# Start-up rework: chunks 0 and 1 handled in half-chunk pieces, filler matmuls on TensorE, constant loads moved to the sync queue, and semaphores and PSUM banks renumbered

A Trainium2 kernel in raw Bass, reviewed for correctness before it was run.

## The reference

~~~python
import numpy as np
import jax
import jax.numpy as jnp
def _softmax(x, axis=-1):
    return jax.nn.softmax(x, axis=axis)
def _gelu(x):
    return jax.nn.gelu(x, approximate=True)
def _silu(x):
    return jax.nn.silu(x)
def _sigmoid(x):
    return jax.nn.sigmoid(x)
def _layernorm(x, axis=-1, eps=1e-05):
    m = jnp.mean(x, axis=axis, keepdims=True)
    v = jnp.var(x, axis=axis, keepdims=True)
    return (x - m) / jnp.sqrt(v + eps)
def _scatter_add(tgt, idx, src, axis=0):
    return tgt.at[idx].add(src)
def _segment_sum(src, seg, n):
    return jax.ops.segment_sum(src, seg, n)
kernel_name = 'mk_adj_resnorm_d1_adj_r2_f619af'
def setup_inputs(seed: int=0):
    np.random.seed(seed)
    _w = jnp.asarray
    def _rec_inputs():
        import jax
        import jax.numpy as jnp
        _gk = jax.random.key(seed)
        x = -0.0002928 + 1 * jax.random.normal(jax.random.fold_in(_gk, 1), (8, 1024, 128), jnp.float32)
        _w = (1.0 + jnp.arange(1024, dtype=jnp.float32)) ** (-0.5)
        _w = _w / _w.mean()
        _pij = jnp.clip(0.015625 * _w[:, None] * _w[None, :], 0.0, 1.0)
        _a = jax.random.uniform(jax.random.fold_in(_gk, 2), (8, 1024, 1024)) < _pij
        adj = _a.astype(jnp.int32)
        return (x, adj)
    x, adj = _rec_inputs()
    def _L0_gnn_setup():
        import jax, jax.numpy as jnp
        import numpy as np
        B, N, D_IN, D_OUT, R = (8, 1024, 128, 128, 4)
        key = jax.random.key(seed)
        k1, k2, k3, k4 = jax.random.split(key, 4)
        x = jax.random.normal(k1, (B, N, D_IN), dtype=jnp.float32)
        adj = jnp.zeros((1,), dtype=jnp.float32)
        relation = jax.random.randint(k2, (B, N, N), 0, R + 1, dtype=jnp.int32)
        weight = jax.random.normal(k3, (R, D_IN, D_OUT), dtype=jnp.float32) * 0.05
        bias = jax.random.normal(k4, (D_OUT,), dtype=jnp.float32) * 0.05
        return {'x': x, 'adj': adj, 'relation': relation, 'weight': weight, 'bias': bias}
    _L0_gnn_all = _L0_gnn_setup()
    _L0_gnn_in = {k: v for k, v in _L0_gnn_all.items() if k in ('adj', 'weight', 'bias')}
    del _L0_gnn_all
    return {'x': x, 'adj': adj, 'L0_gnn_adj': _L0_gnn_in['adj'], 'L0_gnn_weight': _L0_gnn_in['weight'], 'L0_gnn_bias': _L0_gnn_in['bias']}
def reference(x, adj, L0_gnn_adj, L0_gnn_weight, L0_gnn_bias):
    import jax
    import jax.numpy as jnp
    def _L0_gnn_ref(x, adj, relation, weight, bias):
        import jax, jax.numpy as jnp
        import numpy as np
        B, N, D_IN, D_OUT, R = (8, 1024, 128, 128, 4)
        rel_ids = jnp.arange(1, weight.shape[0] + 1, dtype=relation.dtype)
        masks = (relation[None] == rel_ids[:, None, None, None]).astype(x.dtype)
        h = jnp.einsum('rbnm,bmd->rbnd', masks, x)
        y = jnp.einsum('rbnd,rdo->bno', h, weight)
        return y + bias
    x = _layernorm(x + _L0_gnn_ref(x, L0_gnn_adj, adj, L0_gnn_weight, L0_gnn_bias), axis=-1)
    return x
_drawn_inputs = setup_inputs
def setup_inputs(seed=0):
    import zlib
    import numpy as np
    out = dict(_drawn_inputs(seed))
    spreads = {}
    factors = {}
    for name, (base, spread) in spreads.items():
        noise = np.random.default_rng([zlib.crc32(name.encode()), seed]).standard_normal(out[name].shape)
        drawn = base * np.exp(spread * noise) if base else spread * noise
        out[name] = jnp.asarray(drawn.astype(out[name].dtype))
    for name, factor in factors.items():
        out[name] = (out[name] * factor).astype(out[name].dtype)
    return out
~~~

## The kernel before

This version passed the check below.

~~~python
import concourse.bass as bass
from concourse import mybir
from contextlib import ExitStack
WORD = 4
CH = 4
PARTS = 3
ONE_BITS = 0x38
OTHER_BITS = 0xFFFFFFFF ^ (ONE_BITS * 0x01010101)
def relational_layer(nc, x, adj, weight, bias, out):
    fp32, bf16, fp8 = mybir.dt.float32, mybir.dt.bfloat16, mybir.dt.float8e4
    i32, u32 = mybir.dt.int32, mybir.dt.uint32
    ALU, ACT, AX = mybir.AluOpType, mybir.ActivationFunctionType, mybir.AxisListType
    B, N, D = x.shape
    R = weight.shape[0]
    P = 128
    TILES = N // P
    J = N // (WORD * P)
    O = TILES // CH
    HT = 2 * O
    UNITS = CH * B
    HALVES = 2 * B
    NADJ = 8
    NX = 5
    NMASK = 4
    NMT = 6
    NTOTAL = 3
    NBANK = 3
    NTP = 3
    NY = 2
    BANK = 512
    EPS = 1e-5
    LAST = B - 1
    x_p = x.rearrange("b (p t) d -> b p (t d)", p=P)
    out_p = out.rearrange("b (p t) d -> b p (t d)", p=P)
    adj_p = adj.rearrange("b (p c o) m -> b c p (o m)", p=P, c=CH)
    ctx = ExitStack()
    with ctx:
        def sb(name, shape, dt):
            return ctx.enter_context(nc.sbuf_tensor(name, shape, dt))
        def pb(name, shape, dt):
            return ctx.enter_context(nc.psum_tensor(name, shape, dt))
        def sem(name):
            return ctx.enter_context(nc.semaphore(name))
        adj_sb = sb("adj_sb", [P, NADJ, O * N], i32)
        mask = sb("mask", [P, NMASK, O * N], fp8)
        maskT = sb("maskT", [P, NMT, J, O, P, WORD], fp8)
        x_sb = sb("x_sb", [P, NX, TILES, D], fp32)
        x_rest = sb("x_rest", [P, 2, TILES, D], fp32)
        x_fine = sb("x_fine", [P, 2, TILES, D], bf16)
        x_bias = sb("x_bias", [P, 2, TILES, D], fp32)
        h_sb = sb("h_sb", [P, 2, HT, P], fp32)
        w_sb = sb("w_sb", [P, R, D], fp32)
        bias_sb = sb("bias_sb", [P, D], fp32)
        identity = sb("identity", [P, P], fp32)
        ones = sb("ones", [P, P], fp32)
        power = sb("power", [P, TILES], fp32)
        total = sb("total", [P, NTOTAL, TILES, D], fp32)
        stats = sb("stats", [P, 2, TILES, 6], fp32)
        mean_var = sb("mean_var", [P, 2, TILES, 2], fp32)
        var_eps = sb("var_eps", [P, 2, TILES], fp32)
        minus_mean = sb("minus_mean", [P, 2, TILES], fp32)
        scale = sb("scale", [P, 2, TILES], fp32)
        shift = sb("shift", [P, 2, TILES], fp32)
        out_sb = sb("out_sb", [P, B, TILES, D], fp32)
        h_all = out_sb[:, B - R:B]
        seen = sb("seen", [P, BANK], u32)
        above = sb("above", [P, 2], fp32)
        scratch = sb("scratch", [P, 1], fp32)
        flag = sb("flag", [1, 1], i32)
        h_ps = pb("h_ps", [P, NBANK, BANK], fp32)
        y_ps = pb("y_ps", [P, NY, HT, D], fp32)
        tp_ps = pb("tp_ps", [P, NTP, BANK], fp32)
        weights_loaded = sem("weights_loaded")
        bias_loaded = sem("bias_loaded")
        const_set = sem("const_set")
        x_loaded = [sem(f"x_loaded{s}") for s in range(NX)]
        first_loaded = [sem(f"first_loaded{o}") for o in range(O)]
        first_masked = sem("first_masked")
        first_turned = sem("first_turned")
        first_evacuated = sem("first_evacuated")
        first_collected = sem("first_collected")
        adj_loaded = [sem(f"adj_loaded{s}") for s in range(NADJ)]
        masked = sem("masked")
        turned = sem("turned")
        evacuated = sem("evacuated")
        collected = sem("collected")
        rest_made = sem("rest_made")
        x_split = sem("x_split")
        biased = sem("biased")
        multiplied = sem("multiplied")
        h_copied = sem("h_copied")
        projected = sem("projected")
        added = sem("added")
        measured = sem("measured")
        aggregated = sem("aggregated")
        var_ready = sem("var_ready")
        negated = sem("negated")
        scaled = sem("scaled")
        shifted = sem("shifted")
        normed = sem("normed")
        act_normed = sem("act_normed")
        stored = sem("stored")
        flag_step = sem("flag_step")
        flag_counted = sem("flag_counted")
        flag_ready = sem("flag_ready")
        g_loaded = sem("g_loaded")
        g_rest_made = sem("g_rest_made")
        g_split = sem("g_split")
        g_masked = sem("g_masked")
        g_turned = sem("g_turned")
        g_evacuated = sem("g_evacuated")
        g_multiplied = sem("g_multiplied")
        g_h_copied = sem("g_h_copied")
        g_projected = sem("g_projected")
        g_added = sem("g_added")
        g_measured = sem("g_measured")
        g_aggregated = sem("g_aggregated")
        g_var_ready = sem("g_var_ready")
        g_scaled = sem("g_scaled")
        g_normed = sem("g_normed")
        g_stored = sem("g_stored")
        ALL = slice(0, TILES)
        HALF = [slice(0, HT), slice(HT, TILES)]
        QUARTER = [slice(c * O, (c + 1) * O) for c in range(CH)]
        def flat(tiles):
            return tiles.rearrange("p t d -> p (t d)")
        def upper(values):
            return values.bitcast(bf16).rearrange("p t (d two) -> p t two d", two=2)[:, :, 1, :]
        def load_adj(eng, b, ch, slot, done):
            eng.dma_start(adj_sb[:, slot], adj_p[b, ch]).then_inc(done, 16)
        def load_x(eng, b, slot, done):
            eng.dma_start(flat(x_sb[:, slot]), x_p[b]).then_inc(done, 16)
        def store(eng, b, place, tiles, done):
            eng.dma_start(out_p[b][:, tiles.start * D:tiles.stop * D], flat(out_sb[:, place, tiles])).then_inc(done, 16)
        def take_rest(eng, x_slot, slot, done):
            eng.tensor_tensor(x_rest[:, slot], x_sb[:, x_slot], upper(x_sb[:, x_slot]), ALU.subtract).then_inc(done, 1)
        def take_fine(eng, slot, done):
            eng.tensor_tensor(x_fine[:, slot], x_rest[:, slot], upper(x_rest[:, slot]), ALU.subtract).then_inc(done, 1)
        def add_bias(x_slot, slot, done):
            nc.gpsimd.tensor_tensor(x_bias[:, slot], x_sb[:, x_slot],
                                    bias_sb[:, :].unsqueeze(1).to_broadcast([P, TILES, D]), ALU.add).then_inc(done, 1)
        def convert_chunk(slot, done):
            nc.scalar.activation(mask[:, slot % NMASK], adj_sb[:, slot % NADJ], ACT.Copy, saturate=False).then_inc(done, 1)
        def turn_words(slot, bank, tiles, done):
            words = mask[:, slot].bitcast(fp32).rearrange("p (o k j) -> p o j k", o=O, j=J)
            for j in range(J):
                for o in tiles:
                    place = (j * O + o) * P
                    last = nc.tensor.transpose(tp_ps[:, bank, place:place + P], words[:, o, j], identity[:, :])
            last.then_inc(done, 1)
        def evacuate(bank, place, done):
            nc.vector.tensor_copy(maskT[:, place].rearrange("k j o p e -> k (j o p e)").bitcast(u32),
                                  tp_ps[:, bank].bitcast(u32)).then_inc(done, 1)
        def evacuate_tile(bank, place, o, done):
            nc.vector.tensor_copy(maskT[:, place, :, o].rearrange("k j p e -> k j (p e)").bitcast(u32),
                                  tp_ps[:, bank].bitcast(u32).rearrange("k (j o p) -> k j o p", j=J, o=O)[:, :, o]).then_inc(done, 1)
        def part_products(part, x_slot, slot, places, bank):
            n = (places.stop - places.start) * O * P
            for t in range(TILES):
                x_t = (upper(x_sb[:, x_slot]), upper(x_rest[:, slot]), x_fine[:, slot])[part][:, t, :]
                m_t = maskT[:, places, t // WORD, :, :, t % WORD].rearrange("k c o p -> k c (o p)")
                last = nc.tensor.matmul(h_ps[:, bank, 0:n], x_t, m_t,
                                        start=(part == 0 and t == 0), stop=(part == PARTS - 1 and t == TILES - 1))
            return last
        def project(h_of, y, relations, tiles, done, by):
            for n, s in enumerate(range(tiles.start, tiles.stop)):
                for r in range(relations):
                    last = nc.tensor.matmul(y[:, n, :], h_of(r)[:, s], w_sb[:, r, :],
                                            start=(r == 0), stop=(r == relations - 1))
            last.then_inc(done, by)
        def measure_rows(slot, place, tiles, done, by):
            for s in range(tiles.start, tiles.stop):
                last = nc.vector.bn_stats(stats[:, slot, s, :], total[:, place, s, :])
            last.then_inc(done, by)
        def aggregate_rows(slot, tiles, done, by):
            for s in range(tiles.start, tiles.stop):
                last = nc.vector.bn_aggr(mean_var[:, slot, s, :], stats[:, slot, s, :])
            last.then_inc(done, by)
        def lift_variance(slot, tiles, done, by):
            nc.vector.tensor_scalar(var_eps[:, slot, tiles], mean_var[:, slot, tiles, 1], EPS, None, ALU.add).then_inc(done, by)
        def row_scales(slot, tiles, done, by):
            nc.gpsimd.tensor_tensor(scale[:, slot, tiles], var_eps[:, slot, tiles], power[:, tiles], ALU.pow).then_inc(done, by)
        def normalize(b, slot, place, tiles, done, by):
            for s in tiles:
                last = nc.vector.tensor_scalar(out_sb[:, b, s, :], total[:, place, s, :], mean_var[:, slot, s, 0:1],
                                               scale[:, slot, s:s + 1], ALU.subtract, ALU.mult)
            last.then_inc(done, by)
        def bank_of(hf, c=0):
            return (hf + 2 if hf > 1 else 2 * hf) % NBANK if c == 0 else (bank_of(hf) + c) % NBANK
        def tp_bank(u, o=0):
            return (u + 1) % NTP if u > 0 else o
        block = ctx.enter_context(nc.Block())
        @block.sync
        def _(sp):
            def load_unit(u):
                if u >= NADJ:
                    sp.wait_ge(masked, u - NADJ + 1)
                load_adj(sp, u // CH, u % CH, u % NADJ, adj_loaded[u % NADJ])
            def load_batch(b):
                if b >= NX:
                    sp.wait_ge(multiplied, CH * (b - NX + 1))
                    sp.wait_ge(biased, b - NX + 1)
                load_x(sp, b, b % NX, x_loaded[b % NX])
            for o in range(O):
                sp.dma_start(adj_sb[:, 0, o * N:(o + 1) * N], adj_p[0, 0][:, o * N:(o + 1) * N]).then_inc(first_loaded[o], 16)
            load_batch(0)
            for u in range(1, UNITS):
                load_unit(u)
                if u == 3:
                    load_batch(1)
                if u > 1 and u % CH == 1 and u // CH + 1 < B:
                    load_batch(u // CH + 1)
            for b in range(LAST):
                sp.wait_ge(normed, CH * (b + 1))
                sp.wait_ge(act_normed, CH * (b + 1))
                store(sp, b, b, ALL, stored)
            sp.wait_ge(normed, CH * LAST + 2)
            sp.wait_ge(act_normed, CH * LAST + 2)
            store(sp, LAST, LAST, HALF[0], stored)
            for c in range(2):
                sp.wait_ge(normed, CH * LAST + 3 + c)
                sp.wait_ge(act_normed, CH * LAST + 3)
                store(sp, LAST, LAST, QUARTER[2 + c], stored)
            sp.wait_ge(flag_ready, 1)
            again = sp.value_load(flag[0:1, 0:1], min_val=0, max_val=P)
            sp.wait_ge(stored, 16 * (LAST + 3))
            with sp.If(again > 0):
                sp.dma_start(w_sb[:, 1:R, :], weight[1:R].rearrange("r d o -> d r o")).then_inc(weights_loaded, 16)
                sp.sem_inc(g_stored, 16)
                with sp.Fori(0, B) as b:
                    sp.wait_ge(g_stored, 16 * (b + 1))
                    load_x(sp, b, 0, g_loaded)
                    for ch in range(CH):
                        load_adj(sp, b, ch, ch, g_loaded)
                    sp.wait_ge(g_normed, b + 1)
                    store(sp, b, 0, ALL, g_stored)
                sp.wait_ge(g_stored, 16 * (B + 1))
            sp.end_ifs()
        @block.gpsimd
        def _(pool):
            nc.gpsimd.memset(power[:, :], -0.5).then_inc(const_set, 1)
            nc.gpsimd.memset(ones[:, :], 1.0).then_inc(const_set, 1)
            pool.wait_ge(const_set, 2)
            nc.gpsimd.affine_select(identity[:, :], ones[:, :], [[-1, P]], ALU.is_equal, 0.0, base=0,
                                    channel_multiplier=1).then_inc(const_set, 1)
            def rest(b):
                pool.wait_ge(x_loaded[b % NX], 16 * (b // NX + 1))
                if b >= 2:
                    pool.wait_ge(multiplied, CH * (b - 1))
                else:
                    pool.wait_ge(x_split, 1)
                take_rest(nc.gpsimd, b % NX, b % 2, rest_made)
            def fine(b):
                pool.wait_ge(rest_made, b + 1)
                take_fine(nc.gpsimd, b % 2, x_split)
            def bias_on(b):
                pool.wait_ge(x_loaded[b % NX], 16 * (b // NX + 1))
                if b >= 2:
                    pool.wait_ge(added, CH * (b - 1))
                add_bias(b % NX, b % 2, biased)
            def scales(b, tiles, count, by):
                pool.wait_ge(var_ready, count)
                if b >= 2:
                    pool.wait_ge(normed, CH * (b - 1))
                    pool.wait_ge(act_normed, CH * (b - 1))
                nc.gpsimd.tensor_scalar(minus_mean[:, b % 2, tiles], mean_var[:, b % 2, tiles, 0], -1.0, 0.0,
                                        ALU.mult, ALU.add).then_inc(negated, by)
                row_scales(b % 2, tiles, scaled, by)
                pool.wait_ge(scaled, count)
                pool.wait_ge(negated, count)
                nc.gpsimd.tensor_tensor(shift[:, b % 2, tiles], minus_mean[:, b % 2, tiles], scale[:, b % 2, tiles],
                                        ALU.mult).then_inc(shifted, by)
            def scales_half(hf):
                scales(hf // 2, HALF[hf % 2], 2 * (hf + 1), 2)
            pool.wait_ge(bias_loaded, 16)
            bias_on(0)
            for b in range(B):
                if b + 1 < B:
                    rest(b + 1)
                if b >= 1:
                    scales_half(2 * b - 1)
                if b + 1 < B:
                    fine(b + 1)
                    bias_on(b + 1)
                scales_half(2 * b)
            scales(LAST, QUARTER[2], 2 * (HALVES - 1) + 1, 1)
            pool.wait_ge(var_ready, 2 * HALVES)
            row_scales(LAST % 2, QUARTER[3], scaled, 1)
            pool.wait_ge(flag_ready, 1)
            again = pool.value_load(flag[0:1, 0:1], min_val=0, max_val=P)
            with pool.If(again > 0):
                with pool.Fori(0, B) as b:
                    pool.wait_ge(g_loaded, 16 * (1 + CH) * (b + 1))
                    take_rest(nc.gpsimd, 0, 0, g_rest_made)
                    add_bias(0, 0, g_split)
                    pool.wait_ge(g_rest_made, b + 1)
                    take_fine(nc.gpsimd, 0, g_split)
                    pool.wait_ge(g_var_ready, b + 1)
                    row_scales(0, ALL, g_scaled, 1)
            pool.end_ifs()
        @block.scalar
        def _(act):
            def convert(u):
                act.wait_ge(adj_loaded[u % NADJ], 16 * (u // NADJ + (1 if u % NADJ else 0)))
                if u >= NMASK:
                    act.wait_ge(turned, u - NMASK + 1)
                convert_chunk(u, masked)
            def copy_half(hf):
                act.wait_ge(multiplied, 2 * (hf + 1))
                if hf >= 2:
                    act.wait_ge(projected, 2 * (hf - 1))
                nc.scalar.copy(h_sb[:, hf % 2].rearrange("d t p -> d (t p)"), h_ps[:, bank_of(hf)]).then_inc(h_copied, 2)
            def copy_quarter(hf, c):
                act.wait_ge(multiplied, 2 * hf + c + 1)
                if hf >= 2:
                    act.wait_ge(projected, 2 * (hf - 1))
                nc.scalar.copy(h_sb[:, hf % 2, QUARTER[c]].rearrange("d t p -> d (t p)"),
                               h_ps[:, bank_of(hf, c), 0:O * P]).then_inc(h_copied, 1)
            def finish(b, tiles, count, by):
                act.wait_ge(shifted, count)
                for s in tiles:
                    last = nc.scalar.activation(out_sb[:, b, s, :], total[:, b % NTOTAL, s, :], ACT.Identity,
                                                bias=shift[:, b % 2, s:s + 1], scale=scale[:, b % 2, s:s + 1])
                last.then_inc(act_normed, by)
            def finish_half(hf):
                finish(hf // 2, range(HT * (hf % 2) + 1, HT * (hf % 2) + HT, O), 2 * (hf + 1), 2)
            act.dma_start(bias_sb[:, :], bias.unsqueeze(0).to_broadcast([P, D])).then_inc(bias_loaded, 16)
            act.dma_start(w_sb[:, 0, :], weight[0]).then_inc(weights_loaded, 16)
            for o in range(O):
                act.wait_ge(first_loaded[o], 16)
                nc.scalar.activation(mask[:, 0, o * N:(o + 1) * N], adj_sb[:, 0, o * N:(o + 1) * N],
                                     ACT.Copy, saturate=False).then_inc(masked if o == O - 1 else first_masked, 1)
            convert(1)
            convert(2)
            copy_quarter(0, 0)
            convert(3)
            copy_quarter(0, 1)
            convert(4)
            convert(5)
            copy_quarter(1, 0)
            copy_quarter(1, 1)
            convert(6)
            convert(7)
            finish_half(0)
            convert(8)
            for hf in range(2, HALVES - 1):
                copy_half(hf)
                if 2 * hf + 5 < UNITS:
                    convert(2 * hf + 5)
                finish_half(hf - 1)
                if 2 * hf + 6 < UNITS:
                    convert(2 * hf + 6)
            copy_quarter(HALVES - 1, 0)
            copy_quarter(HALVES - 1, 1)
            finish_half(HALVES - 2)
            finish(LAST, (HT + 1,), 2 * (HALVES - 1) + 1, 1)
            act.wait_ge(flag_ready, 1)
            again = act.value_load(flag[0:1, 0:1], min_val=0, max_val=P)
            with act.If(again > 0):
                with act.Fori(0, B) as b:
                    with act.Fori(0, R) as r:
                        for half in range(2):
                            act.wait_ge(g_multiplied, 2 * R * b + 2 * r + half + 1)
                            nc.scalar.copy(h_all[:, r, HALF[half]].rearrange("d t p -> d (t p)"),
                                           h_ps[:, half]).then_inc(g_h_copied, 1)
            act.end_ifs()
        @block.vector
        def _(dve):
            nc.vector.memset(seen[:, :], 0).then_inc(collected, 1)
            def collect(u):
                dve.wait_ge(collected, u + 1)
                nc.vector.tensor_tensor(seen[:, :], seen[:, :], tp_ps[:, tp_bank(u)].bitcast(u32),
                                        ALU.bitwise_or).then_inc(collected, 1)
            def collect_first(o, done):
                words = seen[:, :].rearrange("k (j o p) -> k j o p", j=J, o=O)[:, :, o]
                nc.vector.tensor_tensor(words, words,
                                        tp_ps[:, o].bitcast(u32).rearrange("k (j o p) -> k j o p", j=J, o=O)[:, :, o],
                                        ALU.bitwise_or).then_inc(done, 1)
            def empty_bank(u):
                dve.wait_ge(turned, u + 1)
                if u >= NMT:
                    dve.wait_ge(multiplied, 2 * ((u - NMT) // 2 + 1))
                evacuate(tp_bank(u), u % NMT, evacuated)
                collect(u)
            def add(b, y, c_slice, hf, count, by):
                dve.wait_ge(projected, count)
                dve.wait_ge(biased, b + 1)
                if hf % 2 == 0 and b >= NTOTAL:
                    dve.wait_ge(act_normed, CH * (b - NTOTAL + 1))
                tiles = slice(HT * (hf % 2) + O * c_slice.start, HT * (hf % 2) + O * c_slice.stop)
                nc.vector.tensor_tensor(total[:, b % NTOTAL, tiles], y, x_bias[:, b % 2, tiles], ALU.add).then_inc(added, by)
            def measure(b, tiles, count, by):
                dve.wait_ge(added, count)
                measure_rows(b % 2, b % NTOTAL, tiles, measured, by)
            def variances(b, tiles, count, by):
                dve.wait_ge(measured, count)
                aggregate_rows(b % 2, tiles, aggregated, by)
                dve.wait_ge(aggregated, count)
                lift_variance(b % 2, tiles, var_ready, by)
            def finish(b, tiles, count, by):
                dve.wait_ge(scaled, count)
                normalize(b, b % 2, b % NTOTAL, tiles, normed, by)
            def add_half(hf):
                add(hf // 2, y_ps[:, hf % 2], slice(0, 2), hf, 2 * (hf + 1), 2)
            def measure_half(hf):
                if hf >= 4:
                    dve.wait_ge(shifted, 2 * (hf - 3))
                measure(hf // 2, HALF[hf % 2], 2 * (hf + 1), 2)
                variances(hf // 2, HALF[hf % 2], 2 * (hf + 1), 2)
            def finish_half(hf):
                finish(hf // 2, range(HT * (hf % 2), HT * (hf % 2) + HT, O), 2 * (hf + 1), 2)
            def add_quarter(c):
                add(LAST, y_ps[:, (1 + c) % NY, 0:O], slice(c, c + 1), HALVES - 1, 2 * (HALVES - 1) + c + 1, 1)
            def measure_quarter(c):
                count = 2 * (HALVES - 1) + c + 1
                measure(LAST, QUARTER[2 + c], count, 1)
                variances(LAST, QUARTER[2 + c], count, 1)
            def finish_quarter(c, tiles):
                finish(LAST, tiles, 2 * (HALVES - 1) + c + 1, 1)
            def find_others():
                dve.wait_ge(collected, UNITS + 1)
                nc.vector.tensor_scalar(seen[:, :], seen[:, :], OTHER_BITS, None, ALU.bitwise_and).then_inc(flag_step, 1)
                dve.wait_ge(flag_step, 1)
                nc.vector.reduce_max(above[:, 0:1], seen[:, :], AX.X).then_inc(flag_step, 1)
                dve.wait_ge(flag_step, 2)
                nc.vector.tensor_scalar(above[:, 1:2], above[:, 0:1], 0.0, None, ALU.is_gt).then_inc(flag_step, 1)
            dve.wait_ge(x_loaded[0], 16)
            take_rest(nc.vector, 0, 0, rest_made)
            for o in range(O):
                if o == 0:
                    dve.wait_ge(first_turned, 1)
                else:
                    dve.wait_ge(turned, 1)
                evacuate_tile(o, 0, o, first_evacuated if o < O - 1 else evacuated)
            dve.wait_ge(rest_made, 1)
            take_fine(nc.vector, 0, x_split)
            dve.wait_ge(collected, 1)
            collect_first(0, first_collected)
            collect_first(1, collected)
            empty_bank(1)
            for hf in range(HALVES - 1):
                empty_bank(2 * hf + 2)
                if hf >= 1:
                    add_half(hf - 1)
                empty_bank(2 * hf + 3)
                if hf >= 1:
                    measure_half(hf - 1)
                if hf >= 2:
                    finish_half(hf - 2)
            find_others()
            finish_half(HALVES - 3)
            add_half(HALVES - 2)
            measure_half(HALVES - 2)
            add_quarter(0)
            measure_quarter(0)
            finish_half(HALVES - 2)
            add_quarter(1)
            measure_quarter(1)
            finish_quarter(0, (HT,))
            finish_quarter(1, (HT + O, HT + O + 1))
            dve.wait_ge(flag_counted, 1)
            nc.vector.tensor_copy(flag[:, :], tp_ps[0:1, 0, 0:1]).then_inc(flag_ready, 1)
            dve.wait_ge(flag_ready, 1)
            again = dve.value_load(flag[0:1, 0:1], min_val=0, max_val=P)
            with dve.If(again > 0):
                with dve.Fori(0, B) as b:
                    dve.wait_ge(g_loaded, 16 * (1 + CH) * (b + 1))
                    nc.vector.memset(scratch[:, :], 0.0)
                    for r in range(R):
                        for ch in range(CH):
                            k = CH * R * b + CH * r + ch
                            if r > 0:
                                dve.wait_ge(g_turned, k - NMASK + 1)
                                nc.vector.memset(scratch[:, :], 0.0)
                            nc.vector.tensor_scalar(mask[:, ch], adj_sb[:, ch], float(r + 1), None, ALU.is_equal,
                                                    saturate=False).then_inc(g_masked, 1)
                            dve.wait_ge(g_turned, k + 1)
                            if r > 0:
                                dve.wait_ge(g_multiplied, 2 * R * b + 2 * r + ch // 2 - 1)
                            evacuate(ch % NTP, ch, g_evacuated)
                    dve.wait_ge(g_projected, 2 * (b + 1))
                    dve.wait_ge(g_split, 2 * (b + 1))
                    for half in range(2):
                        last = nc.vector.tensor_tensor(total[:, 0, HALF[half]], y_ps[:, half], x_bias[:, 0, HALF[half]], ALU.add)
                    last.then_inc(g_added, 1)
                    dve.wait_ge(g_added, b + 1)
                    measure_rows(0, 0, ALL, g_measured, 1)
                    dve.wait_ge(g_measured, b + 1)
                    nc.vector.memset(scratch[:, :], 0.0)
                    aggregate_rows(0, ALL, g_aggregated, 1)
                    dve.wait_ge(g_aggregated, b + 1)
                    lift_variance(0, ALL, g_var_ready, 1)
                    dve.wait_ge(g_scaled, b + 1)
                    normalize(0, 0, 0, range(TILES), g_normed, 1)
            dve.end_ifs()
        @block.tensor
        def _(pe):
            def x_ready(part, b):
                if part == 0:
                    pe.wait_ge(x_loaded[b % NX], 16 * (b // NX + 1))
                elif part == 1:
                    pe.wait_ge(rest_made, b + 1)
                else:
                    pe.wait_ge(x_split, b + 1)
            def turn(u):
                pe.wait_ge(masked, u + 1)
                if u >= 2:
                    pe.wait_ge(evacuated, max(1, u - NTP + 1))
                    pe.wait_ge(collected, max(1, u - NTP + 1) + 1)
                turn_words(u % NMASK, tp_bank(u), range(O), turned)
            def project_half(hf):
                pe.wait_ge(h_copied, 2 * (hf + 1))
                if hf >= 2:
                    pe.wait_ge(added, 2 * (hf - 1))
                project(lambda r: h_sb[:, hf % 2], y_ps[:, hf % 2], 1, HALF[0], projected, 2)
            def project_quarter(hf, c):
                pe.wait_ge(h_copied, 2 * hf + c + 1)
                pe.wait_ge(added, 2 * (hf - 1 + c))
                project(lambda r: h_sb[:, hf % 2], y_ps[:, (1 + c) % NY], 1, QUARTER[c], projected, 1)
            def products_half(hf):
                b = hf // 2
                place = 2 * hf % NMT
                pe.wait_ge(evacuated, 2 * hf + 2)
                for part in range(PARTS):
                    if hf % 2 == 0:
                        x_ready(part, b)
                    last = part_products(part, b % NX, b % 2, slice(place, place + 2), bank_of(hf))
                    if part == 0:
                        turn(2 * hf + 2)
                    if part == 1:
                        project_half(hf - 1)
                        turn(2 * hf + 3)
                last.then_inc(multiplied, 2)
            def products_quarter(hf, c):
                b = hf // 2
                place = (2 * hf + c) % NMT
                pe.wait_ge(evacuated, 2 * hf + c + 1)
                for part in range(PARTS):
                    if hf % 2 == 0 and c == 0:
                        x_ready(part, b)
                    last = part_products(part, b % NX, b % 2, slice(place, place + 1), bank_of(hf, c))
                last.then_inc(multiplied, 1)
            pe.wait_ge(const_set, 3)
            pe.wait_ge(first_masked, 1)
            turn_words(0, 0, (0,), first_turned)
            pe.wait_ge(masked, 1)
            turn_words(0, 1, (1,), turned)
            products_quarter(0, 0)
            turn(1)
            products_quarter(0, 1)
            turn(2)
            products_quarter(1, 0)
            turn(3)
            pe.wait_ge(weights_loaded, 16)
            project_half(0)
            products_quarter(1, 1)
            turn(4)
            turn(5)
            for hf in range(2, HALVES - 1):
                products_half(hf)
            products_quarter(HALVES - 1, 0)
            project_half(HALVES - 2)
            project_quarter(HALVES - 1, 0)
            products_quarter(HALVES - 1, 1)
            pe.wait_ge(flag_step, 3)
            nc.tensor.matmul(tp_ps[0:1, 0, 0:1], above[:, 1:2], ones[:, 0:1], start=True, stop=True).then_inc(flag_counted, 1)
            project_quarter(HALVES - 1, 1)
            pe.wait_ge(flag_ready, 1)
            again = pe.value_load(flag[0:1, 0:1], min_val=0, max_val=P)
            with pe.If(again > 0):
                pe.wait_ge(weights_loaded, 32)
                with pe.Fori(0, B) as b:
                    with pe.Fori(0, R) as r:
                        for half in range(2):
                            for ch in (2 * half, 2 * half + 1):
                                pe.wait_ge(g_masked, CH * R * b + CH * r + ch + 1)
                                turn_words(ch, ch % NTP, range(O), g_turned)
                            pe.wait_ge(g_split, 2 * (b + 1))
                            nc.tensor.matmul(h_ps[:, half, 0:1], x_fine[:, 0, 0, :], x_fine[:, 0, 0, 0:1],
                                             start=True, stop=True)
                            pe.wait_ge(g_evacuated, CH * R * b + CH * r + 2 * half + 2)
                            nc.tensor.matmul(h_ps[:, half, 0:1], x_fine[:, 0, 0, :], x_fine[:, 0, 0, 0:1],
                                             start=True, stop=True)
                            for part in range(PARTS):
                                last = part_products(part, 0, 0, slice(2 * half, 2 * half + 2), half)
                            last.then_inc(g_multiplied, 1)
                            pe.wait_ge(g_h_copied, 2 * R * b + 2 * r + half + 1)
                            pe.wait_ge(flag_ready, 1)
                    for half in range(2):
                        project(lambda r: h_all[:, r], y_ps[:, half], R, HALF[half], g_projected, 1)
            pe.end_ifs()
_INS = ['x', 'adj', 'L0_gnn_weight', 'L0_gnn_bias']
def kernel(**inputs):
    import numpy as _np
    import concourse.bacc as _bacc
    from concourse import mybir as _mybir
    from concourse.bass_utils import run_bass_kernel_spmd as _run
    nc = _bacc.Bacc("TRN2", target_bir_lowering=False, num_devices=1)
    arrays, args = {}, []
    for name in _INS:
        a = _np.ascontiguousarray(inputs[name])
        arrays[f"in_{name}_dram"] = a
        args.append(nc.dram_tensor(f"in_{name}_dram", a.shape, _mybir.dt.from_np(a.dtype), kind="ExternalInput").ap())
    x = inputs['x']
    out = nc.dram_tensor("out_0_dram", x.shape, _mybir.dt.from_np(_np.dtype(x.dtype)), kind="ExternalOutput").ap()
    relational_layer(nc, *args, out)
    r = _run(nc, [arrays], core_ids=[0])
    return r.results[0]["out_0_dram"]
~~~

## The change

The start of the pipeline is cut finer. The first two adjacency chunks are loaded, converted, transposed, evacuated and collected in half-chunk pieces, with their own semaphores for all but the collecting, so TensorE gets work sooner. While it waits for data, TensorE runs matmuls on a zeroed tile so that its clock is already raised when the real products begin. The bias and first weight loads move behind the early adjacency loads on the sync queue, and bank rotation and wait counts are rebased so that chunks from 2 onward keep their per-chunk semaphores.

~~~diff
--- before.py
+++ after.py
@@ -25,8 +25,9 @@
     NMT = 6
     NTOTAL = 3
     NBANK = 3
     NTP = 3
+    PIECED = 2
     NY = 2
     BANK = 512
     EPS = 1e-5
     LAST = B - 1
@@ -64,8 +65,9 @@
         out_sb = sb("out_sb", [P, B, TILES, D], fp32)
         h_all = out_sb[:, B - R:B]
         seen = sb("seen", [P, BANK], u32)
         above = sb("above", [P, 2], fp32)
+        warm = sb("warm", [P, BANK], bf16)
         scratch = sb("scratch", [P, 1], fp32)
         flag = sb("flag", [1, 1], i32)
         h_ps = pb("h_ps", [P, NBANK, BANK], fp32)
         y_ps = pb("y_ps", [P, NY, HT, D], fp32)
@@ -73,13 +75,13 @@
         weights_loaded = sem("weights_loaded")
         bias_loaded = sem("bias_loaded")
         const_set = sem("const_set")
         x_loaded = [sem(f"x_loaded{s}") for s in range(NX)]
-        first_loaded = [sem(f"first_loaded{o}") for o in range(O)]
-        first_masked = sem("first_masked")
-        first_turned = sem("first_turned")
-        first_evacuated = sem("first_evacuated")
-        first_collected = sem("first_collected")
+        warm_set = sem("warm_set")
+        piece_loaded = [sem(f"piece_loaded{n}") for n in range(PIECED * O)]
+        piece_masked = sem("piece_masked")
+        piece_turned = sem("piece_turned")
+        piece_evacuated = sem("piece_evacuated")
         adj_loaded = [sem(f"adj_loaded{s}") for s in range(NADJ)]
         masked = sem("masked")
         turned = sem("turned")
         evacuated = sem("evacuated")
@@ -187,26 +189,41 @@
             last.then_inc(done, by)
         def bank_of(hf, c=0):
             return (hf + 2 if hf > 1 else 2 * hf) % NBANK if c == 0 else (bank_of(hf) + c) % NBANK
         def tp_bank(u, o=0):
-            return (u + 1) % NTP if u > 0 else o
+            return (PIECED * O + u - PIECED if u >= PIECED else O * u + o) % NTP
+        def gathered(u):
+            return u + 1 + PIECED * (O - 1) if u >= PIECED else O * u + 1
+        def wait_chunk(eng, by_piece, by_chunk, u):
+            if u >= PIECED:
+                eng.wait_ge(by_chunk, u - PIECED + 1)
+            else:
+                eng.wait_ge(by_piece, O * (u + 1))
         block = ctx.enter_context(nc.Block())
         @block.sync
         def _(sp):
             def load_unit(u):
                 if u >= NADJ:
-                    sp.wait_ge(masked, u - NADJ + 1)
+                    wait_chunk(sp, piece_masked, masked, u - NADJ)
                 load_adj(sp, u // CH, u % CH, u % NADJ, adj_loaded[u % NADJ])
             def load_batch(b):
                 if b >= NX:
                     sp.wait_ge(multiplied, CH * (b - NX + 1))
                     sp.wait_ge(biased, b - NX + 1)
                 load_x(sp, b, b % NX, x_loaded[b % NX])
-            for o in range(O):
-                sp.dma_start(adj_sb[:, 0, o * N:(o + 1) * N], adj_p[0, 0][:, o * N:(o + 1) * N]).then_inc(first_loaded[o], 16)
+            def load_piece(u, o):
+                sp.dma_start(adj_sb[:, u, o * N:(o + 1) * N],
+                             adj_p[0, u][:, o * N:(o + 1) * N]).then_inc(piece_loaded[O * u + o], 16)
+            load_piece(0, 0)
+            load_piece(0, 1)
             load_batch(0)
-            for u in range(1, UNITS):
+            load_piece(1, 0)
+            load_piece(1, 1)
+            for u in range(PIECED, UNITS):
                 load_unit(u)
+                if u == CH:
+                    sp.dma_start(bias_sb[:, :], bias.unsqueeze(0).to_broadcast([P, D])).then_inc(bias_loaded, 16)
+                    sp.dma_start(w_sb[:, 0, :], weight[0]).then_inc(weights_loaded, 16)
                 if u == 3:
                     load_batch(1)
                 if u > 1 and u % CH == 1 and u // CH + 1 < B:
                     load_batch(u // CH + 1)
@@ -237,8 +254,9 @@
                 sp.wait_ge(g_stored, 16 * (B + 1))
             sp.end_ifs()
         @block.gpsimd
         def _(pool):
+            nc.gpsimd.memset(warm[:, :], 0.0).then_inc(warm_set, 1)
             nc.gpsimd.memset(power[:, :], -0.5).then_inc(const_set, 1)
             nc.gpsimd.memset(ones[:, :], 1.0).then_inc(const_set, 1)
             pool.wait_ge(const_set, 2)
             nc.gpsimd.affine_select(identity[:, :], ones[:, :], [[-1, P]], ALU.is_equal, 0.0, base=0,
@@ -300,11 +318,11 @@
             pool.end_ifs()
         @block.scalar
         def _(act):
             def convert(u):
-                act.wait_ge(adj_loaded[u % NADJ], 16 * (u // NADJ + (1 if u % NADJ else 0)))
+                act.wait_ge(adj_loaded[u % NADJ], 16 * (u // NADJ + (1 if u % NADJ >= PIECED else 0)))
                 if u >= NMASK:
-                    act.wait_ge(turned, u - NMASK + 1)
+                    wait_chunk(act, piece_turned, turned, u - NMASK)
                 convert_chunk(u, masked)
             def copy_half(hf):
                 act.wait_ge(multiplied, 2 * (hf + 1))
                 if hf >= 2:
@@ -323,15 +341,13 @@
                                                 bias=shift[:, b % 2, s:s + 1], scale=scale[:, b % 2, s:s + 1])
                 last.then_inc(act_normed, by)
             def finish_half(hf):
                 finish(hf // 2, range(HT * (hf % 2) + 1, HT * (hf % 2) + HT, O), 2 * (hf + 1), 2)
-            act.dma_start(bias_sb[:, :], bias.unsqueeze(0).to_broadcast([P, D])).then_inc(bias_loaded, 16)
-            act.dma_start(w_sb[:, 0, :], weight[0]).then_inc(weights_loaded, 16)
-            for o in range(O):
-                act.wait_ge(first_loaded[o], 16)
-                nc.scalar.activation(mask[:, 0, o * N:(o + 1) * N], adj_sb[:, 0, o * N:(o + 1) * N],
-                                     ACT.Copy, saturate=False).then_inc(masked if o == O - 1 else first_masked, 1)
-            convert(1)
+            for u in range(PIECED):
+                for o in range(O):
+                    act.wait_ge(piece_loaded[O * u + o], 16)
+                    nc.scalar.activation(mask[:, u, o * N:(o + 1) * N], adj_sb[:, u, o * N:(o + 1) * N],
+                                         ACT.Copy, saturate=False).then_inc(piece_masked, 1)
             convert(2)
             copy_quarter(0, 0)
             convert(3)
             copy_quarter(0, 1)
@@ -367,18 +383,21 @@
         @block.vector
         def _(dve):
             nc.vector.memset(seen[:, :], 0).then_inc(collected, 1)
             def collect(u):
-                dve.wait_ge(collected, u + 1)
+                dve.wait_ge(collected, gathered(u))
                 nc.vector.tensor_tensor(seen[:, :], seen[:, :], tp_ps[:, tp_bank(u)].bitcast(u32),
                                         ALU.bitwise_or).then_inc(collected, 1)
-            def collect_first(o, done):
+            def collect_piece(u, o):
                 words = seen[:, :].rearrange("k (j o p) -> k j o p", j=J, o=O)[:, :, o]
-                nc.vector.tensor_tensor(words, words,
-                                        tp_ps[:, o].bitcast(u32).rearrange("k (j o p) -> k j o p", j=J, o=O)[:, :, o],
-                                        ALU.bitwise_or).then_inc(done, 1)
+                turned_words = tp_ps[:, tp_bank(u, o)].bitcast(u32).rearrange("k (j o p) -> k j o p", j=J, o=O)[:, :, o]
+                dve.wait_ge(collected, O * u + o + 1)
+                nc.vector.tensor_tensor(words, words, turned_words, ALU.bitwise_or).then_inc(collected, 1)
+            def empty_piece(u, o):
+                dve.wait_ge(piece_turned, O * u + o + 1)
+                evacuate_tile(tp_bank(u, o), u, o, piece_evacuated)
             def empty_bank(u):
-                dve.wait_ge(turned, u + 1)
+                dve.wait_ge(turned, u - PIECED + 1)
                 if u >= NMT:
                     dve.wait_ge(multiplied, 2 * ((u - NMT) // 2 + 1))
                 evacuate(tp_bank(u), u % NMT, evacuated)
                 collect(u)
@@ -417,28 +436,26 @@
                 variances(LAST, QUARTER[2 + c], count, 1)
             def finish_quarter(c, tiles):
                 finish(LAST, tiles, 2 * (HALVES - 1) + c + 1, 1)
             def find_others():
-                dve.wait_ge(collected, UNITS + 1)
+                dve.wait_ge(collected, gathered(UNITS))
                 nc.vector.tensor_scalar(seen[:, :], seen[:, :], OTHER_BITS, None, ALU.bitwise_and).then_inc(flag_step, 1)
                 dve.wait_ge(flag_step, 1)
                 nc.vector.reduce_max(above[:, 0:1], seen[:, :], AX.X).then_inc(flag_step, 1)
                 dve.wait_ge(flag_step, 2)
                 nc.vector.tensor_scalar(above[:, 1:2], above[:, 0:1], 0.0, None, ALU.is_gt).then_inc(flag_step, 1)
+            empty_piece(0, 0)
+            empty_piece(0, 1)
             dve.wait_ge(x_loaded[0], 16)
             take_rest(nc.vector, 0, 0, rest_made)
-            for o in range(O):
-                if o == 0:
-                    dve.wait_ge(first_turned, 1)
-                else:
-                    dve.wait_ge(turned, 1)
-                evacuate_tile(o, 0, o, first_evacuated if o < O - 1 else evacuated)
+            collect_piece(0, 0)
             dve.wait_ge(rest_made, 1)
             take_fine(nc.vector, 0, x_split)
-            dve.wait_ge(collected, 1)
-            collect_first(0, first_collected)
-            collect_first(1, collected)
-            empty_bank(1)
+            empty_piece(1, 0)
+            collect_piece(0, 1)
+            empty_piece(1, 1)
+            collect_piece(1, 0)
+            collect_piece(1, 1)
             for hf in range(HALVES - 1):
                 empty_bank(2 * hf + 2)
                 if hf >= 1:
                     add_half(hf - 1)
@@ -502,12 +519,12 @@
                     pe.wait_ge(rest_made, b + 1)
                 else:
                     pe.wait_ge(x_split, b + 1)
             def turn(u):
-                pe.wait_ge(masked, u + 1)
-                if u >= 2:
-                    pe.wait_ge(evacuated, max(1, u - NTP + 1))
-                    pe.wait_ge(collected, max(1, u - NTP + 1) + 1)
+                before = u - NTP if u >= PIECED + NTP else (u + 1 - PIECED) // O
+                pe.wait_ge(masked, u - PIECED + 1)
+                wait_chunk(pe, piece_evacuated, evacuated, before)
+                pe.wait_ge(collected, gathered(before + 1))
                 turn_words(u % NMASK, tp_bank(u), range(O), turned)
             def project_half(hf):
                 pe.wait_ge(h_copied, 2 * (hf + 1))
                 if hf >= 2:
@@ -519,9 +536,9 @@
                 project(lambda r: h_sb[:, hf % 2], y_ps[:, (1 + c) % NY], 1, QUARTER[c], projected, 1)
             def products_half(hf):
                 b = hf // 2
                 place = 2 * hf % NMT
-                pe.wait_ge(evacuated, 2 * hf + 2)
+                wait_chunk(pe, piece_evacuated, evacuated, 2 * hf + 1)
                 for part in range(PARTS):
                     if hf % 2 == 0:
                         x_ready(part, b)
                     last = part_products(part, b % NX, b % 2, slice(place, place + 2), bank_of(hf))
@@ -533,21 +550,33 @@
                 last.then_inc(multiplied, 2)
             def products_quarter(hf, c):
                 b = hf // 2
                 place = (2 * hf + c) % NMT
-                pe.wait_ge(evacuated, 2 * hf + c + 1)
+                wait_chunk(pe, piece_evacuated, evacuated, 2 * hf + c)
                 for part in range(PARTS):
                     if hf % 2 == 0 and c == 0:
                         x_ready(part, b)
                     last = part_products(part, b % NX, b % 2, slice(place, place + 1), bank_of(hf, c))
                 last.then_inc(multiplied, 1)
+            def keep_warm(times):
+                for _ in range(times):
+                    nc.tensor.matmul(h_ps[:, NBANK - 1, :], warm[:, 0:P], warm[:, :], start=True, stop=True)
+            pe.wait_ge(warm_set, 1)
+            keep_warm(9)
             pe.wait_ge(const_set, 3)
-            pe.wait_ge(first_masked, 1)
-            turn_words(0, 0, (0,), first_turned)
-            pe.wait_ge(masked, 1)
-            turn_words(0, 1, (1,), turned)
+            def turn_piece(u, o):
+                pe.wait_ge(piece_masked, O * u + o + 1)
+                if O * u + o >= NTP:
+                    pe.wait_ge(piece_evacuated, O * u + o - NTP + 1)
+                    pe.wait_ge(collected, O * u + o - NTP + 2)
+                turn_words(u, tp_bank(u, o), (o,), piece_turned)
+            turn_piece(0, 0)
+            keep_warm(2)
+            turn_piece(0, 1)
+            keep_warm(2)
             products_quarter(0, 0)
-            turn(1)
+            turn_piece(1, 0)
+            turn_piece(1, 1)
             products_quarter(0, 1)
             turn(2)
             products_quarter(1, 0)
             turn(3)
~~~

## The check

The check is the build for the chip, then a run in the instruction-level simulator with its race detector on. The run must end, and the outputs must be finite and agree with the reference within bounds. The ways it can end:

A. it passes
B. a data race: two accesses to the same memory (SBUF, PSUM or DRAM) that nothing orders, a PSUM bank conflict among them
C. a semaphore race: a wait that different increments can meet, or an increment or clear that is not ordered with a wait and can change what the wait sees
D. deadlock or hang: instructions wait on each other for ever, whether the build finds the cycle, the simulator stops, or the run times out
E. NaN or inf turns up in an output or on the way
F. wrong values: finite, but they differ from the reference by more than the check allows
G. a read of memory that was never written or still holds another tile's data, or an access out of bounds
H. the build refuses the kernel: no space, an operand or instruction that the hardware rules do not allow, or a check of the builder such as low-precision accumulation
I. the chip stops the program with an error

## The review, before the run

Constants: O=2, PIECED=2, NTP=3, NMASK=4, NADJ=8, NMT=6, UNITS=32.

**Transpose banks (highest risk).** `tp_bank` gives pieces (0,0), (0,1), (1,0), (1,1) banks 0, 1, 2, 0. Chunk u≥2 gets (u+2)%3, so chunks 2, 3, 4, 5 get 1, 2, 0, 1. Each reuse was checked:
- Piece (1,1) overwrites bank 0. It waits `piece_evacuated` ≥ 1 and `collected` ≥ 2, which are the seen memset plus collect (0,0).
- `turn(2)`: before=0, so it waits `piece_evacuated` ≥ 2 and `collected` ≥ 3. That covers piece (0,1) in bank 1.
- `turn(3)` and `turn(4)`: before=1, so they wait 4 and 5. That covers (1,0) in bank 2 and (1,1) in bank 0.
- `turn(5)`: before=2, so it waits `evacuated` ≥ 1 and `collected` ≥ 6, which is chunk 2 in bank 1. From there the distance is always three chunks.

No piece shares a bank with an unread one, so TensorE and VectorE do not meet in a bank.

**Final flag matmul.** It writes bank 0, which now holds chunk 31 (33%3=0). `products_quarter(15, 1)` has already waited `evacuated` ≥ 30. `flag_step` ≥ 3 follows `collected` ≥ `gathered(32)` = 35. Both reads of chunk 31 are therefore finished.

**`collected` count.** It is one memset, four pieces and thirty chunks, which makes 35. The piece waits are 1, 2, 3, 4. `collect(2)` waits 5, so every read-modify-write of `seen` follows the previous one.

**Mask and adjacency slots.** `convert(4)` and `convert(5)` wait `piece_turned` ≥ 2 and 4. `convert(6)` waits `turned` ≥ 1. Loads 8 and 9 wait `piece_masked` ≥ 2 and 4, and load 10 waits `masked` ≥ 1. `adj_loaded[0]` and `adj_loaded[1]` first count at chunks 8 and 9, and `u % NADJ >= PIECED` gives 16 there. Slots 2 to 7 give 16, then 32. Each piece DMA has its own semaphore.

**maskT.** Products of chunks 0 and 1 wait `piece_evacuated` ≥ 2 and 4. Chunk 2 waits `evacuated` ≥ 1, and chunk 31 waits 30. `empty_bank(6)` still waits `multiplied` ≥ 2 before reusing place 0.

**Deadlock.**
- VectorE empties (0,0) and (0,1), then makes rest, collect (0,0) and fine. All of that precedes its wait for `piece_turned` ≥ 3.
- TensorE's first quarter needs only those results, then turns (1,0) and (1,1). The latter needs `collected` ≥ 2, which is already met.
- `turn(2)` needs collect (0,1), which VectorE issues before it waits for piece (1,1).
- `turn(3)` needs five collects, and all of them precede `empty_bank(2)`.
- ScalarE's `copy_quarter(0, 0)` comes after `convert(2)`, and the chunk it copies does not depend on later conversions.
- The bias and weight DMAs come after `load_unit(4)`, before the sync queue's first blocking wait at u=8.

**Filler matmuls (least trusted).** `keep_warm` writes all of `h_ps` bank 2 repeatedly with nothing reading it between. The stream is one engine, and the Trainium skill's TensorE page says matmuls start and complete in program order. The accumulating products already depend on that order. All thirteen fillers precede `products_quarter(0, 0)`. The first real user of bank 2 is `products_quarter(1, 0)`, which begins with `start=True`, and ScalarE reads the bank only at `multiplied` ≥ 3. `warm` is zeroed and guarded by `warm_set`. The output is 512 fp32, exactly one bank.

**Uninitialised reads.** `evacuate_tile` and `collect_piece` read only the `o` columns that their piece wrote, and the two pieces together fill both halves of each chunk.

**Space.** `warm` adds 1 KiB per partition, for about 180 KiB in all. PSUM use stays at eight banks. The semaphore total rises by two and stays under the 256 on the core, of which some are reserved.

**Numerics.** The arithmetic is unchanged. The reference adjacency holds only 0 and 1, so the general path stays unentered. No removed `first_*` name is still referenced.

Chances: A 91%, B 3%, C 1%, D 2%, E 0.5%, F 1%, G 0.5%, H 0.7%, I 0.3%.

Forecast: A.

## The result

The version passed the check. It also gave the right result on a Trainium2 chip.

## Why

The run ended with right values and the race detector reported nothing, so the explanation lies in the counts. They can be worked out from the code. No run with a line left out is shown, so every slip below is reasoned and not run.

**Transposes into PSUM.** Under `(PIECED * O + u - PIECED if u >= PIECED else O * u + o) % NTP`, the four pieces use banks 0, 1, 2, 0, and chunks 2, 3, 4 use 1, 2, 0. Each of those chunks replaces a piece, so its wait must count pieces. `before = u - NTP if u >= PIECED + NTP else (u + 1 - PIECED) // O` gives 0, 1, 1. `turn` then waits for `piece_evacuated` at 2, 4, 4 and `collected` at 3, 5, 5. From chunk 5 on, it names the chunk three earlier.

Other waits on TensorE back these up. `products_quarter(0, 1)` already waits for four evacuated pieces before `turn(2)`. Dropping one `collected` wait might therefore not give wrong values. Whether the race detector would accept that is not settled.

**VectorE order against TensorE order.** On TensorE, `products_quarter(0, 0)` stands before `turn_piece(1, 0)`, and its later parts wait for `rest_made` and `x_split`. VectorE makes both before `empty_piece(1, 0)`, which waits for `piece_turned` at 3. Had `empty_piece(1, 0)` stood ahead of `take_rest(nc.vector, 0, 0, rest_made)`, VectorE would wait for a transpose queued behind products that wait for VectorE: a deadlock.

**Adjacency semaphores.** Chunk 1 now joins chunk 0 in not incrementing `adj_loaded`, so slots 0 and 1 count from chunks 8 and 9. The line `(1 if u % NADJ >= PIECED else 0)` makes chunk 9 wait for 16. The old test `if u % NADJ` would ask for 32. ScalarE would then hold at `convert(9)`. On the sync queue the second increment of that slot belongs to `load_unit(17)`, which waits for `masked` at 8, the count that `convert(9)` supplies. Both would wait for ever.

**The collected words.** `collected` ends at 35: the memset, four pieces and thirty chunks. `gathered(UNITS)` is 35. With the old `UNITS + 1` the wait would pass at 33 and would not itself cover the last two updates. The wait for 34 in `collect(31)` covers the first of them; whether later work on VectorE orders the read of `seen` after the other is not settled.

**The flag matmul.** It writes bank 0, which now holds chunk 31 (33 % 3 = 0). TensorE has waited for `evacuated` at 30 in `products_quarter(15, 1)`, and `pe.wait_ge(flag_step, 3)` follows the wait for 35. Both readers of the chunk are finished.

**Filler matmuls.** All thirteen write bank 2 of `h_ps` before `products_quarter(0, 0)`. The first real user is `products_quarter(1, 0)`, on the same engine. Its first matmul has `start=True`, and ScalarE reads the bank only after `multiplied` reaches 3. Fillers placed after that product and before its copy would have replaced its result. `pe.wait_ge(warm_set, 1)` keeps the operand from being read unwritten.

**Not settled.** The adjacency input holds only 0 and 1, so by the code the branch under `again > 0` is not entered: not run. No timing is shown, so the gain from smaller pieces and fillers is unknown.

## On a chip

The chip run also gave the right result, so correctness on these inputs is shown there, though the general branch stays not run. Whether the fillers raise TensorE's clock in time is open: the Trainium skill's page "TensorE: Matmul & The Clock Gate" says the activity window is free-running, and no time was shown.

## The review in hindsight

The forecast was right. The deciding step was counting the new bank map against the waits for every early reuse: "chunks 2, 3, 4, 5 get 1, 2, 0, 1", followed by the wait values of each `turn`. Noticing that the flag matmul's bank had become chunk 31's bank mattered as well, since it is a side effect of renumbering far from the start-up code.

Two small flaws remain. The review says "`turn(3)` needs five collects", but the count of five is four collects and the memset of `seen`; the conclusion is unaffected. It also called the filler matmuls "least trusted" beside "highest risk" for the transpose banks, although one engine writes the fillers' bank and its reader is far away. The renumbered counts carried more risk: the old conditions at `adj_loaded` and `collected` would have led to a hang and to a wait two counts short of the total, and the review checked the new values without saying so.

## What to carry to other kernels

When the first trips of a pipeline get semaphores of their own, recount every wait on the old semaphores, including second uses of the slots those trips filled and totals awaited at the end. When bank rotation is renumbered, list the last occupant of each bank that a later, unrelated instruction writes. When work is cut finer, lay the two engines' programs side by side and check that no engine waits for a piece queued behind work that needs something which that engine does only after the wait.
